# A change to a kernel

A Trainium2 kernel in raw Bass. Each change is traced through the code before it is run; then its result is given, and at the end why.

## The inputs

From the reference program:

~~~python
kernel_name = 'mk_gnn_ffn_d2_gnn_r8_30ad30'
~~~

The reference program's inputs, by name, type and shape:

~~~text
x: float32 [6250, 256]
src: int32 [100000]
dst: int32 [100000]
L0_gnn_W: float32 [256, 256]
L0_gnn_a_l: float32 [1, 4, 64]
L0_gnn_a_r: float32 [1, 4, 64]
L0_ffn_Wr: float32 [256, 8]
L0_ffn_br: float32 [8]
L0_ffn_W1: float32 [8, 256, 512]
L0_ffn_b1: float32 [8, 512]
L0_ffn_W2: float32 [8, 512, 256]
L0_ffn_b2: float32 [8, 256]
L0_ffn_gamma: float32 [256]
L0_ffn_beta: float32 [256]
L1_gnn_W1: float32 [512, 256]
L1_gnn_g1: float32 [512]
L1_gnn_b1: float32 [512]
L1_gnn_W2: float32 [256, 512]
L1_gnn_g2: float32 [256]
L1_gnn_b2: float32 [256]
L1_ffn_gate_w: float32 [256, 8]
L1_ffn_gate_b: float32 [8]
L1_ffn_w1: float32 [8, 256, 1024]
L1_ffn_b1: float32 [8, 1024]
L1_ffn_w2: float32 [8, 1024, 256]
L1_ffn_b2: float32 [8, 256]
~~~

## The kernel

This version passes the check below. Parts that the changes do not touch are left out, as marked.

~~~python
from contextlib import ExitStack
import concourse.bass as bass
from concourse import mybir
ALU = mybir.AluOpType
ACT = mybir.ActivationFunctionType
AX = mybir.AxisListType
F32 = mybir.dt.float32
F16 = mybir.dt.float16
I32 = mybir.dt.int32
P = 128
N = 6250
D = 256
TILES = 49
NP = TILES * P
PADS = NP - N
UNROLL = 7
GROUPS = TILES // UNROLL
E = 100000
# ... lines 19 to 25 stand in the diff
F0, X0 = 512, 8
F1, X1 = 1024, 8
CAP0 = 977.0
CAP = 977
IC = 512
SLOTS = 1024
EPS = 1e-5
assert E == EP * EC and (E + TILES * (P - 1)) // P < ET
class Ctx:
    pass
def groups(eng, body):
    with eng.Fori(0, GROUPS // 2) as i:
# ... lines 38 to 42 left out
def setup(nc, c, ctx, x):
    sb = lambda name, shape, dt: ctx.enter_context(nc.sbuf_tensor(name, shape, dt))
    c.iota = sb("iota", [P, ET], F32)
    c.iota16 = sb("iota16", [P, ET], F16)
# ... lines 47 to 55 left out
    c.headsel = sb("headsel", [4, HEADS, P], F32)
    made = nc_sem(nc, c, "consts_made")
    copied = nc_sem(nc, c, "x_copied")
    with nc.Block() as block:
        @block.gpsimd
        def _(pool):
            nc.gpsimd.iota(c.iota[:, :], [[1, ET]], base=0, channel_multiplier=0,
                           allow_small_or_imprecise_dtypes=True).then_inc(made, 1)
            nc.gpsimd.iota(c.iota16[:, :], [[1, ET]], base=0, channel_multiplier=0,
# ... lines 65 to 72 left out
        def _(dve):
# ... lines 74 to 78 left out
            for h in range(HEADS):
# ... lines 80 to 82 left out
        def _(sp):
            sp.dma_start(c.x0[0:N, :], x[:, :]).then_inc(copied, 16)
            sp.wait_ge(made, 7)
            sp.dma_start(c.x0[N:NP, :], c.zeros[0:PADS, 0:D]).then_inc(copied, 16)
            sp.dma_start(c.slots_in[0:X1 * SLOTS, :].rearrange("(p r) d -> p r d", p=P),
                         c.zeros[:, 0:D].unsqueeze(1).broadcast_to([P, X1 * SLOTS // P, D])).then_inc(copied, 16)
            sp.wait_ge(copied, 48)
# ... lines 90 to 96 left out
def skewed(eng, stages, total, u):
    for t in range(u):
        for lag, body in stages:
            if t >= lag:
                body(t - lag, (t - lag) % u, (t - lag) // u)
    with eng.Fori(1, total // u) as i:
        for k in range(u):
            for lag, body in stages:
                body(i * u + (k - lag), (k - lag) % u, i - 1 if k < lag else i)
    for t in range(total, total + max(lag for lag, _ in stages)):
        for lag, body in stages:
            if t - lag < total:
                body(t - lag, (t - lag) % u, (t - lag) // u)
def sort_edges(nc, c, src, dst):
    c.phase = "sort"
    sem = lambda name: nc_sem(nc, c, name)
    place_ready, onehot, paid, spread, placed, unpacked = (
        sem(s) for s in "place_ready onehot paid spread placed unpacked".split())
    cleared, emptied_table, positioned, copied, passed, returned = (
        sem(s) for s in "cleared emptied_table positioned copied passed returned".split())
    sent = [sem(f"sent{s}") for s in range(4)]
    loaded = {"dst": sem("loaded_dst"), "src": sem("loaded_src")}
    split, counted, summed, based, ended, table, masked, scanned, picked, gathered_pos, usedhit, pos_whole = (
        {t: sem(f"{s}_{t}") for t in ("dst", "src")}
        for s in ("split counted summed based ended table masked scanned picked gathered_pos usedhit "
                  "pos_whole").split())
    U = 4
    B = 10
    HC = EC // 2
    with ExitStack() as ctx:
        sb = lambda name, shape, dt: ctx.enter_context(nc.sbuf_tensor(f"sort_{name}", shape, dt))
        ps = lambda name, shape: ctx.enter_context(nc.psum_tensor(f"sort_{name}", shape, F32))
# ... lines 129 to 140 left out
        ge = sb("ge", [TILES, ET], F32)
        lo1 = sb("lo1", [EP, U, P], F16)
        l12 = sb("l12", [EP, U, 2, P], F16)
        hot = sb("hot", [EP, U, ET], F16)
        dlo, dhi = sb("dlo", [EP, U, P], F16), sb("dhi", [EP, U, TILES], F16)
        u1, u2, u3 = (sb(n, [P, ET], I32) for n in ("u1", "u2", "u3"))
        trio = sb("trio", [EP, 3, EC], I32)
        few = sb("few", [EP, 4, B, 3], I32)
        back = sb("back", [P, ET, 2], I32)
        accs = [ps("acc1", [P, 2, 512]), ps("acc2", [P, 2, 512])]
        psd, pss = ps("psd", [P, 512]), ps("pss", [P, 512])
        ps_pos = ps("pos", [P, 2, 512])
# ... lines 153 to 155 left out
        def _(sp):
# ... lines 157 to 159 left out
            sp.wait_ge(cleared, 1)
# ... lines 161 to 165 left out
        def _(pool):
            pool.memset(back[:, :, :], 0).then_inc(cleared, 1)
            pool.wait_ge(emptied_table, 16)
            pool.wait_ge(positioned, 3)
            def batch(i, s):
                pool.sem_inc(passed, 1)
                pool.tensor_copy(few[:, s, :, :].rearrange("p b w -> p w b"),
                                 trio[:, :, bass.ds((4 * i + s) * B, B)]).then_inc(copied, 1)
                pool.wait_ge(copied, 4 * i + s + 1)
                pool.sem_inc(passed, 1)
                for k in range(B):
                    pool.indirect_dma_start(out=c.slots_dst[:, :], in_=few[:, s, k, 1:3], in_offset=None,
                                            out_offset=bass.IndirectOffsetOnAxis(ap=few[:, s, k, 0:1], axis=0)
# ... lines 179 to 181 left out
            with pool.Fori(1, EC // (4 * B)) as i:
# ... lines 183 to 188 left out
        def dve_positions(dve, t, bucket_of):
            n = [0]
            def step(ins):
                ins.then_inc(split[t], 1)
                n[0] += 1
                dve.wait_ge(split[t], n[0])
# ... lines 195 to 213 left out
            with dve.Fori(0, TILES) as b:
# ... lines 215 to 222 left out
            step(dve.tensor_tensor(inc[:, :], inc[:, :], nt[:, :], ALU.subtract))
# ... lines 224 to 231 left out
            dve.wait_ge(table[t], 1)
# ... lines 233 to 243 left out
            with dve.Fori(0, TILES // 2) as i:
# ... lines 245 to 253 left out
            if t == "dst":
                step(dve.tensor_scalar(cum[:, :], plo[:, :], float(ET), None, ALU.mult))
# ... lines 256 to 258 left out
        def _(dve):
            dve_positions(dve, "dst", c.buc_d)
            dve_positions(dve, "src", c.buc_s)
            def factors(t, k, turn):
# ... lines 263 to 269 left out
            skewed(dve, [(0, factors)], EC, U)
# ... lines 271 to 281 left out
            step(dve.tensor_tensor(c.idx_s[:, 0:ET], u3[:, :], u2[:, :], ALU.subtract))
            step(dve.tensor_copy(c.deg[:, :], psd[:, 0:TILES]))
            dve.wait_ge(returned, 17)
            step(dve.tensor_scalar(c.idx_d[:, 0:ET], back[:, :, 0], -1.0, float(ZROW), ALU.mult, ALU.add))
            step(dve.tensor_scalar(c.loc_d[:, :], back[:, :, 1], -1.0, None, ALU.add))
            step(dve.tensor_scalar(c.idx_d[:, ET:ET + 4], u2[:, 0:4], 0.0, None, ALU.mult))
            step(dve.tensor_scalar(c.idx_s[:, ET:ET + 4], u2[:, 0:4], 0.0, None, ALU.mult))
        @block.scalar
        def _(act):
            def pay(t, k, turn):
                act.wait_ge(place_ready, t + 1)
                act.wait_ge(spread, t + 1)
                nc.scalar.activation(l12[:, k, 0, :], lo1[:, k, :], ACT.Copy, scale=pay1[:, bass.ds(t, 1)])
                nc.scalar.activation(l12[:, k, 1, :], lo1[:, k, :], ACT.Copy, scale=pay2[:, bass.ds(t, 1)]
                                     ).then_inc(paid, 1)
            skewed(act, [(0, pay)], EC, U)
        def pe_positions(pe, t):
# ... lines 299 to 311 left out
            last.then_inc(table[t], 1)
# ... lines 313 to 320 left out
            with pe.Fori(0, TILES // 2) as i:
# ... lines 322 to 329 left out
        def _(pe):
# ... lines 331 to 338 left out
            def place(t, k, turn):
# ... lines 340 to 347 left out
            skewed(pe, [(0, place)], EC, U)
# ... lines 349 to 353 left out
def normalise(dve, sem, rooted, g, x, out, st, mean, rstd, var, done=0):
# ... lines 355 to 361 left out
        last = dve.bn_stats(st[:, k, :], x[:, k, :])
    step(last)
    step(dve.tensor_tensor(mean[:, :], st[:, :, 1], st[:, :, 4], ALU.add))
    step(dve.tensor_tensor(tmp[:, :], st[:, :, 1], st[:, :, 4], ALU.subtract))
# ... lines 366 to 372 left out
    for k in range(UNROLL):
        last = dve.tensor_scalar(out[:, k, :], x[:, k, :], mean[:, k:k + 1], rstd[:, k:k + 1], ALU.subtract,
# ... lines 375 to 378 left out
def root(pool, c, sem, rooted, passed, g, rstd, var, done=0):
# ... lines 380 to 385 left out
def project_heads(nc, c, W, a_l, a_r):
    c.phase = "heads"
    sem = lambda name: nc_sem(nc, c, name)
    wloaded, rooted, lnstep, normed, turned, xt_made, projected, evac, passed = (
        sem(s) for s in "wloaded rooted lnstep normed turned xt_made projected evac passed".split())
    xin, stored = [sem("xin0"), sem("xin1")], [sem("stored0"), sem("stored1")]
    with ExitStack() as ctx:
        sb = lambda name, shape, dt: ctx.enter_context(nc.sbuf_tensor(f"heads_{name}", shape, dt))
        ps = lambda name, shape: ctx.enter_context(nc.psum_tensor(f"heads_ps_{name}", shape, F32))
# ... lines 395 to 401 left out
        pst, psh = ps("pst", [P, 2, 512]), ps("psh", [P, 2, 512])
        block = ctx.enter_context(nc.Block())
        @block.sync
        def _(sp):
            sp.dma_start(w[:, :, 0:D], W.rearrange("(k p) d -> p k d", p=P)).then_inc(wloaded, 16)
# ... lines 407 to 416 left out
        def _(dve):
# ... lines 418 to 424 left out
            for k in range(2):
                for j in range(2):
                    step(dve.tensor_tensor(prod[:, :], w[:, k, 0:D], al[:, j, :], ALU.mult))
                    at = D + 4 * (1 - j)
                    step(dve.tensor_reduce(w[:, k, at:at + 4], prod[:, :].rearrange("p (h d) -> p h d", h=HEADS),
                                           AX.X, ALU.add))
            base = n[0]
            def body(g, s, j):
                dve.wait_ge(xin[s], 16 * j + 16)
                dve.wait_ge(turned, g * UNROLL + UNROLL)
# ... lines 435 to 438 left out
        def _(act):
# ... lines 440 to 443 left out
            def body(g, s, j):
                act.wait_ge(stored[s], 32 * j + 32)
                for k in range(UNROLL):
                    t, q = g * UNROLL + k, (s + k) % 2
                    act.wait_ge(turned, t + 15)
                    act.wait_ge(projected, t + 1)
                    nc.scalar.copy(xt[:, q, :, :], pst[:, q, 0:2 * P]).then_inc(xt_made, 1)
                    act.wait_ge(projected, t + 3)
                    nc.scalar.copy(ht[:, s, k, :], psh[:, q, 0:D + 4])
                    nc.scalar.copy(c.hlm[:, bass.ds(t * 8, 4)], psh[:, q, D + 4:D + 8]).then_inc(evac, 1)
                act.wait_ge(evac, g * UNROLL + UNROLL + 2)
                act.dma_start(rows(c.t_h, g, D + 4), ht[:, s, :, :]).then_inc(stored[s], 16)
# ... lines 456 to 460 left out
        def _(pe):
            pe.sem_inc(turned, 14)
            pe.sem_inc(projected, 2)
            pe.wait_ge(lnstep, 8)
            def body(g, s, j):
                pe.wait_ge(normed, g + 3)
                for k in range(UNROLL):
                    t, q = g * UNROLL + k, (s + k) % 2
                    pe.wait_ge(xt_made, t + 1)
                    for b in range(2):
                        last = pe.transpose(pst[:, q, b * P:(b + 1) * P], xn[:, s, k, b * P:(b + 1) * P], c.ident[:, :])
                    last.then_inc(turned, 1)
                    pe.wait_ge(xt_made, t + 3)
                    pe.wait_ge(evac, t + 1)
                    for b in range(2):
                        last = pe.matmul(psh[:, q, 0:D + 8], xt[:, q, b, :], w[:, b, :], start=(b == 0), stop=(b == 1))
                    last.then_inc(projected, 1)
            groups(pe, body)
# ... lines 479 to 498 stand in the diff
def neighbour_max(nc, c):
    c.phase = "nmax"
    R = 4
# ... lines 502 to 508 stand in the diff
        few = sb("few", [P, 4, 4], I32)
        hr = sb("hr", [P, RING, 4], F32)
        oh = sb("oh", [P, RING, P], F32)
        diag = sb("diag", [P, R, HEADS, P], F32)
        pen = sb("pen", [P, R, P], F32)
        junk = sb("junk", [P, HEADS, P], F32)
        tmax = sb("tmax", [P, R, 4], F32)
        best = sb("best", [P, TILES * 4], F32)
        tmp = sb("tmp", [P, TILES, 4], F32)
        ps_oh, ps_all = ps("oh", [P, R, 512]), ps("all", [P, R, 512])
        block = ctx.enter_context(nc.Block())
        @block.gpsimd
        def _(pool):
            gather_rows(pool, c.idx_s, few, c.t_hr, hr, gathered, spread, copied, passed)
        @block.tensor
        def _(pe):
            pe.sem_inc(turned, RING)
# ... lines 526 to 532 stand in the diff
                pe.wait_ge(diag_act, t + 1)
                pe.wait_ge(diag_dve, t + 1)
                pe.wait_ge(reduced, t + 1)
                pe.matmul(ps_all[:, k % R, :], c.ones[:, :], diag[:, k % R, :, :].rearrange("p h e -> p (h e)"),
                          start=True, stop=True).then_inc(spread, 1)
            skewed(pe, [(0, turn), (1, every_node)], ET, RING)
        @block.scalar
# ... lines 540 to 546 stand in the diff
                last.then_inc(diag_act, 1)
            def penalty(t, k, turn_):
                act.wait_ge(turned, t + RING + 1)
                act.wait_ge(reduced, t + 1)
                nc.scalar.activation(pen[:, k % R, :], ps_oh[:, k % R, 0:P], ACT.Copy, bias=LOW, scale=-LOW
                                     ).then_inc(pen_made, 1)
            skewed(act, [(0, penalty), (0, diagonal)], ET, RING)
        @block.vector
# ... lines 555 to 567 stand in the diff
            def reduce(t, k, turn_):
# ... lines 569 to 581 stand in the diff
                                                    1.0, LOW, ALU.add, ALU.max, tmax[:, q, h:h + 1])
                last.then_inc(reduced, 1)
# ... lines 584 to 595 stand in the diff
            dve.wait_ge(cleared, 2)
            dve.scalar_tensor_tensor(out=hl[:, :, 4:8], in0=tmp[:, :, :], scalar=0.2, in1=tmp[:, :, :], op0=ALU.mult,
                                     op1=ALU.max).then_inc(cleared, 1)
            dve.wait_ge(cleared, 3)
# ... lines 600 to 693 stand in the diff
    sem = lambda name: nc_sem(nc, c, name)
    rooted, lnstep, summed, normed, used, passed, counted, allsummed = (
        sem(s) for s in "rooted lnstep summed normed used passed counted allsummed".split())
    xin, stored = [sem("xin0"), sem("xin1")], [sem("stored0"), sem("stored1")]
    with ExitStack() as ctx:
        sb = lambda name, shape, dt: ctx.enter_context(nc.sbuf_tensor(f"close_{name}", shape, dt))
        x, x1, xn = (sb(n, [P, 2, UNROLL, D], F32) for n in ("x", "x1", "xn"))
        den = sb("den", [P, UNROLL, HEADS], F32)
        ln = ln_buffers(sb)
        pcol = ctx.enter_context(nc.psum_tensor("close_pcol", [P, 2, 512], F32))
# ... lines 704 to 714 left out
        def _(dve):
            dve.sem_inc(summed, 2)
            def body(g, s, j):
                acc = c.acc[:, bass.ds(g * (UNROLL * W), UNROLL * W)].rearrange("p (k w) -> p k w", w=W)
                att = acc[:, :, 0:D].rearrange("p k (h d) -> p k h d", h=HEADS)
                dve.tensor_scalar(den[:, :, :], acc[:, :, D:W], 1e-30, None, ALU.max).then_inc(counted, 1)
# ... lines 721 to 723 left out
                dve.tensor_tensor(att, att, den[:, :, :].unsqueeze(3).broadcast_to([P, UNROLL, HEADS, HD]), ALU.mult
# ... lines 725 to 764 left out
def choose_experts(nc, c, Wr, br):
    c.phase = "choose"
    sem = lambda name: nc_sem(nc, c, name)
    loaded, step, given, expd = (sem(s) for s in "loaded step given expd".split())
    with ExitStack() as ctx:
        sb = lambda name, shape, dt: ctx.enter_context(nc.sbuf_tensor(f"choose_{name}", shape, dt))
        wr, brow = sb("wr", [P, 2, X0], F32), sb("brow", [P, X0], F32)
# ... lines 772 to 777 left out
        def _(sp):
            sp.dma_start(wr[:, :, :], Wr.rearrange("(k p) e -> p k e", p=P)).then_inc(loaded, 16)
            sp.dma_start(brow[:, :], br.rearrange("(a e) -> a e", a=1).broadcast_to([P, X0])).then_inc(loaded, 16)
        @block.tensor
        def _(pe):
            pe.wait_ge(loaded, 32)
            pe.wait_ge(step, 2)
            for b in range(2):
                last = pe.matmul(plog[:, 0:X0], mean[:, b, :], wr[:, b, :], start=(b == 0), stop=(b == 1))
            last.then_inc(given, 1)
        @block.scalar
        def _(act):
            act.wait_ge(expd, 1)
            nc.scalar.activation(e[:, :], v[:, :], ACT.Exp).then_inc(given, 1)
            act.wait_ge(expd, 2)
            nc.scalar.activation(e[:, :], v[:, :], ACT.Exp).then_inc(given, 1)
            act.wait_ge(expd, 3)
            nc.scalar.activation(two[:, 2:3], two[:, 0:1], ACT.Exp).then_inc(given, 1)
        @block.vector
        def _(dve):
# ... lines 798 to 802 left out
            def softmax(nth):
                do(dve.tensor_reduce(one[:, 0:1], v[:, :], AX.X, ALU.max))
                do(dve.tensor_scalar(v[:, :], v[:, :], one[:, 0:1], None, ALU.subtract))
# ... lines 806 to 820 left out
            for m in range(2):
# ... lines 822 to 826 left out
                do(dve.tensor_tensor(w[:, :], w[:, :], eq[:, :], ALU.subtract))
            do(dve.tensor_copy(c.chosen[0:1, :], one[0:1, 4:6]))
            do(dve.tensor_tensor(two[:, 0:1], one[:, 3:4], one[:, 2:3], ALU.subtract))
# ... lines 830 to 834 left out
def experts0(nc, c, W1, b1, W2, b2, gamma, beta):
# ... lines 836 to 838 left out
    sem = lambda name: nc_sem(nc, c, name)
    (wloaded, wready, rooted, lnstep, turned, xt_made, hidden, gelued, mixed, emptied, passed, step, out) = (
        sem(s) for s in ("wloaded wready rooted lnstep turned xt_made hidden gelued mixed emptied passed step "
                         "out").split())
    xin, stored = [sem("xin0"), sem("xin1")], [sem("stored0"), sem("stored1")]
    with ExitStack() as ctx:
        sb = lambda name, shape, dt: ctx.enter_context(nc.sbuf_tensor(f"experts0_{name}", shape, dt))
        ps = lambda name, shape: ctx.enter_context(nc.psum_tensor(f"experts0_ps_{name}", shape, F32))
# ... lines 847 to 857 left out
        pst, psh, psy = ps("t", [P, 2, 512]), ps("h", [P, 2, 512]), ps("y", [P, 2, 512])
# ... lines 859 to 880 left out
        def _(pe):
            pe.sem_inc(hidden, 2)
            pe.wait_ge(wready, 1)
            def body(g, s, j):
                pe.wait_ge(xin[s], 32 * j + 32)
                for k in range(UNROLL):
# ... lines 887 to 890 left out
                    last.then_inc(turned, 1)
# ... lines 892 to 909 left out
        def _(act):
# ... lines 911 to 915 left out
            def body(g, s, j):
                act.wait_ge(hidden, g * (4 * FC) + 2)
                for k in range(UNROLL):
                    act.wait_ge(turned, g * UNROLL + k + 1)
                    nc.scalar.copy(xt[:, :, k * P:(k + 1) * P],
# ... lines 921 to 971 left out
def prepare_conv(nc, c):
    c.phase = "prep"
    sem = lambda name: nc_sem(nc, c, name)
    rooted, lnstep, normed, passed, step, powd = (sem(s) for s in "rooted lnstep normed passed step powd".split())
    xin, stored = [sem("xin0"), sem("xin1")], [sem("stored0"), sem("stored1")]
    with ExitStack() as ctx:
        sb = lambda name, shape, dt: ctx.enter_context(nc.sbuf_tensor(f"prep_{name}", shape, dt))
# ... lines 979 to 1017 left out
                dis = c.dis[:, bass.ds(g * UNROLL, UNROLL)].unsqueeze(2).broadcast_to([P, UNROLL, D])
                dve.tensor_tensor(xs[:, s], xn[:, s], dis, ALU.mult).then_inc(step, 1)
                dve.wait_ge(step, 2 * g + 4)
                dve.sem_inc(passed, 1)
                dve.tensor_copy(c.acc[:, bass.ds(g * (UNROLL * D), UNROLL * D)],
                                xs[:, s].rearrange("p k d -> p (k d)")).then_inc(step, 1)
                dve.wait_ge(step, 2 * g + 5)
                dve.sem_inc(normed, 1)
            groups(dve, body)
def aggregate(nc, c, tag, table):
# ... lines 1028 to 1034 stand in the diff
        oh = ctx.enter_context(nc.sbuf_tensor(f"{tag}_oh", [P, RING, P], F32))
        ps_sum = ctx.enter_context(nc.psum_tensor(f"{tag}_sum", [P, 4, 512], F32))
        block = ctx.enter_context(nc.Block())
        @block.gpsimd
        def _(pool):
            gather_rows(pool, c.idx_d, few, table, sent, gathered, scattered, copied, passed)
        @block.tensor
        def _(pe):
# ... lines 1043 to 1050 stand in the diff
            skewed(pe, [(0, scatter)], ET, RING)
        @block.vector
        def _(dve):
            dve.sem_inc(added, 4)
            def hots(t, k, turn_):
                if k % 4 == 0:
                    dve.wait_ge(scattered, t + 4)
                    one_hots(dve, c, c.loc_d, oh, t, k).then_inc(oh_made, 1)
            def add(t, k, turn_):
                b = dve.value_load(c.buc_d[0:1, bass.ds(t, 1)], min_val=0, max_val=TILES - 1)
                dve.wait_ge(scattered, t + RING + 1)
                dve.wait_ge(added, t + 4)
                here = c.acc[:, bass.ds(b * D, D)]
                dve.tensor_tensor(here, here, ps_sum[:, k % 4, 0:D], ALU.add).then_inc(added, 1)
            skewed(dve, [(0, hots), (3, add)], ET, RING)
            dve.wait_ge(added, ET + 4)
def conv_hidden(nc, c, W1t, g1, b1, W2t):
# ... lines 1068 to 1071 left out
    sem = lambda name: nc_sem(nc, c, name)
    (wloaded, scaled, turned, xt_made, hidden, statted, kept, passed, step, rooted, relued, sent, emptied, out) = (
        sem(s) for s in ("wloaded scaled turned xt_made hidden statted kept passed step rooted relued sent emptied "
                         "out").split())
    stored = [sem("stored0"), sem("stored1")]
    with ExitStack() as ctx:
        sb = lambda name, shape, dt: ctx.enter_context(nc.sbuf_tensor(f"conv_{name}", shape, dt))
        ps = lambda name, shape: ctx.enter_context(nc.psum_tensor(f"conv_ps_{name}", shape, F32))
# ... lines 1080 to 1088 left out
        pst, psh = ps("t", [P, 2, 512]), ps("h", [P, 4, 512])
        with nc.Block() as block:
# ... lines 1091 to 1099 left out
            def _(dve):
                dve.sem_inc(turned, 14)
                def body(g, s, j):
                    acc = c.acc[:, bass.ds(g * (UNROLL * D), UNROLL * D)].rearrange("p (k d) -> p k d", d=D)
                    dis = c.dis[:, bass.ds(g * UNROLL, UNROLL)].unsqueeze(2).broadcast_to([P, UNROLL, D])
                    dve.wait_ge(turned, g * UNROLL + 14)
                    dve.tensor_tensor(ag[:, :, :], acc, dis, ALU.mult).then_inc(scaled, 1)
                    for m in range(2 * FC):
                        f, half = m // 2, m % 2
                        n = LAST if isinstance(g, int) and half else NH
# ... lines 1110 to 1114 left out
            def _(act):
                act.sem_inc(xt_made, 2)
                act.sem_inc(kept, 4)
                def body(g, s, j):
                    act.wait_ge(hidden, g * (2 * FC) + 4)
                    for k in range(UNROLL):
                        act.wait_ge(turned, g * UNROLL + k + 15)
                        nc.scalar.copy(xt[:, :, k * P:(k + 1) * P],
                                       pst[:, (s + k) % 2, 0:2 * P].rearrange("p (b n) -> p b n", b=2)).then_inc(xt_made, 1)
                    for m in range(2 * FC):
                        f, half = m // 2, m % 2
                        act.wait_ge(hidden, g * (2 * FC) + m + 5)
                        nc.scalar.copy(y1[:, f, bass.ds(g * (UNROLL * P) + half * NH, NH)], psh[:, m % 4, 0:NH]
# ... lines 1128 to 1130 left out
            def _(pe):
                pe.sem_inc(hidden, 4)
                pe.wait_ge(wloaded, 64)
                def body(g, s, j):
                    pe.wait_ge(scaled, g + 1)
                    for k in range(UNROLL):
# ... lines 1137 to 1140 left out
                        last.then_inc(turned, 1)
# ... lines 1142 to 1150 left out
        psy = ps("y", [P, 2, 512])
# ... lines 1152 to 1157 left out
        def _(dve):
# ... lines 1159 to 1171 left out
            do(dve.tensor_tensor(coef[:, 4, :], gb[:, 1, :], coef[:, 3, :], ALU.subtract))
# ... lines 1173 to 1198 left out
        def _(act):
            act.wait_ge(step, 5)
            def body(g, s, j):
                act.wait_ge(sent, g * UNROLL + 1)
                for f in range(FC):
                    last = nc.scalar.activation(hid[:, f, :], y1[:, f, bass.ds(g * (UNROLL * P), UNROLL * P)], ACT.Relu,
                                                bias=coef[:, 4, f:f + 1], scale=coef[:, 2, f:f + 1])
# ... lines 1206 to 1219 left out
def close_conv(nc, c, g2, b2, gate_w, gate_b):
    c.phase = "closeconv"
    sem = lambda name: nc_sem(nc, c, name)
    (loaded, scaled, meaned, squared, used, varied, step, rooted, lnstep, passed, normed, turned, xt_made, given,
     taken, done2) = (sem(s) for s in ("loaded scaled meaned squared used varied step rooted lnstep passed normed "
                                       "turned xt_made given taken done2").split())
    xin, stored = [sem("xin0"), sem("xin1")], [sem("stored0"), sem("stored1")]
    with ExitStack() as ctx:
        sb = lambda name, shape, dt: ctx.enter_context(nc.sbuf_tensor(f"closeconv_{name}", shape, dt))
        ps = lambda name, shape: ctx.enter_context(nc.psum_tensor(f"closeconv_ps_{name}", shape, F32))
# ... lines 1230 to 1233 left out
        ps_m, ps_v = ps("m", [P, 512]), ps("v", [P, 512])
        with nc.Block() as block:
# ... lines 1236 to 1243 left out
            def _(pe):
# ... lines 1245 to 1255 left out
                def add_squares(g, s, j):
                    pe.wait_ge(squared, g + 1)
                    for k in range(UNROLL):
                        real = vones if isinstance(g, int) and k == UNROLL - 1 else c.ones
# ... lines 1260 to 1268 left out
            def _(dve):
# ... lines 1270 to 1277 left out
                def scale(g, s, j):
# ... lines 1279 to 1284 left out
                groups(dve, scale)
# ... lines 1286 to 1289 left out
                def square(g, s, j):
                    dve.wait_ge(used, g + GROUPS + 1)
                    dve.tensor_tensor(view(g), view(g), wide, ALU.subtract).then_inc(done2, 1)
# ... lines 1293 to 1305 left out
        pst, psg = ps("t", [P, 2, 512]), ps("g", [P, 2, 512])
# ... lines 1307 to 1319 left out
        def _(dve):
# ... lines 1321 to 1323 left out
            def body(g, s, j):
# ... lines 1325 to 1330 left out
                dve.wait_ge(turned, g * UNROLL + UNROLL)
# ... lines 1332 to 1346 left out
        def _(act):
# ... lines 1348 to 1350 left out
            def body(g, s, j):
# ... lines 1352 to 1354 left out
                for k in range(UNROLL):
                    act.wait_ge(turned, g * UNROLL + k + 15)
                    nc.scalar.copy(xt[:, (s + k) % 2], pst[:, (s + k) % 2, 0:2 * P].rearrange("p (b n) -> p b n", b=2)
# ... lines 1358 to 1362 left out
        def _(pe):
            pe.sem_inc(turned, 14)
            def body(g, s, j):
                pe.wait_ge(normed, g + 3)
                for k in range(UNROLL):
# ... lines 1368 to 1371 left out
                    last.then_inc(turned, 1)
# ... lines 1373 to 1378 left out
def route(nc, c):
    c.phase = "route"
    sem = lambda name: nc_sem(nc, c, name)
    step, given, peed = (sem(s) for s in "step given peed".split())
    T8 = TILES * X1
    with ExitStack() as ctx:
        sb = lambda name, shape, dt: ctx.enter_context(nc.sbuf_tensor(f"route_{name}", shape, dt))
        p, e, oh, inc, tot, before, tmp = (sb(n, [P, T8], F32) for n in "p e oh inc tot before tmp".split())
        mx, sm, pm, idx, pos, kept, to, node = (sb(n, [P, TILES], F32) for n in "mx sm pm idx pos kept to node".split())
# ... lines 1388 to 1397 left out
        def _(act):
            act.wait_ge(given, 1)
            nc.scalar.activation(e[:, :], p[:, :], ACT.Exp).then_inc(peed, 1)
        @block.tensor
        def _(pe):
            pe.wait_ge(given, 2)
            pe.matmul(ps1[:, 0:T8], c.below[:, :], oh[:, :], start=True, stop=True)
            pe.matmul(ps2[:, 0:T8], c.ones[:, :], oh[:, :], start=True, stop=True).then_inc(peed, 1)
        @block.vector
        def _(dve):
# ... lines 1408 to 1413 left out
            do(dve.tensor_tensor(te(p), te(c.logit), w8(mx), ALU.subtract))
# ... lines 1415 to 1420 left out
            do(dve.tensor_tensor(te(oh), te(p), w8(pm), ALU.is_lt))
            eight = c.iota[:, 0:X1].unsqueeze(1).broadcast_to([P, TILES, X1])
            do(dve.tensor_scalar(oh[:, :], oh[:, :], 100.0, None, ALU.mult))
            do(dve.tensor_tensor(te(tmp), te(oh), eight, ALU.add))
            do(dve.tensor_reduce(idx[:, :], te(tmp), AX.X, ALU.min))
            do(dve.tensor_tensor(te(oh), w8(idx), eight, ALU.is_equal))
            do(dve.tensor_scalar(oh[:, T8 - X1:T8], oh[:, T8 - X1:T8], c.valid[:, 0:1], None, ALU.mult))
# ... lines 1428 to 1434 left out
            do(dve.tensor_tensor(before[:, :], inc[:, :], tot[:, :], ALU.subtract))
            do(dve.tensor_tensor(te(tmp), before[:, :].rearrange("p (e t) -> p t e", e=X1), te(ps1[:, 0:T8]), ALU.add))
            do(dve.tensor_tensor(tmp[:, :], tmp[:, :], oh[:, :], ALU.mult))
# ... lines 1438 to 1447 left out
            do(dve.tensor_tensor(to[:, :], pos[:, :], node[:, :], ALU.subtract))
            do(dve.tensor_tensor(to[:, :], to[:, :], kept[:, :], ALU.mult))
            do(dve.tensor_tensor(c.put[:, :], to[:, :], node[:, :], ALU.add))
def dispatch(nc, c):
    c.phase = "dispatch"
    sem = lambda name: nc_sem(nc, c, name)
    copied, passed, free = (sem(s) for s in "copied passed free".split())
    xin, sent = [sem("xin0"), sem("xin1")], [sem("sent0"), sem("sent1")]
    with ExitStack() as ctx:
        sb = lambda name, shape, dt: ctx.enter_context(nc.sbuf_tensor(f"dispatch_{name}", shape, dt))
        x = sb("x", [P, 2, UNROLL, D], F32)
        few = sb("few", [P, 2, UNROLL], I32)
# ... lines 1460 to 1467 left out
        def _(pool):
            pool.sem_inc(free, 2)
            def send(g, s, j):
                pool.wait_ge(xin[s], 16 * j + 16)
                pool.sem_inc(passed, 1)
                pool.tensor_copy(few[:, s, :], c.put[:, bass.ds(g * UNROLL, UNROLL)]).then_inc(copied, 1)
                pool.wait_ge(copied, g + 1)
                pool.sem_inc(passed, 1)
                for k in range(UNROLL):
                    pool.indirect_dma_start(out=c.slots_in[:, :], in_=x[:, s, k, :], in_offset=None,
                                            out_offset=bass.IndirectOffsetOnAxis(ap=few[:, s, k:k + 1], axis=0)
# ... lines 1479 to 1482 left out
def experts1(nc, c, w1, b1, w2, b2):
# ... lines 1484 to 1487 left out
    sem = lambda name: nc_sem(nc, c, name)
    (turned, xt_made, hidden, relued, mixed, emptied, wfree, yfree, passed) = (
        sem(s) for s in "turned xt_made hidden relued mixed emptied wfree yfree passed".split())
    loaded, stored = [sem("loaded0"), sem("loaded1")], [sem("stored0"), sem("stored1")]
    with ExitStack() as ctx:
        sb = lambda name, shape, dt: ctx.enter_context(nc.sbuf_tensor(f"experts1_{name}", shape, dt))
        ps = lambda name, shape: ctx.enter_context(nc.psum_tensor(f"experts1_ps_{name}", shape, F32))
# ... lines 1495 to 1500 left out
        pst, psh, psy = ps("t", [P, 2, 512]), ps("h", [P, 2, 512]), ps("y", [P, 2, 512])
        block = ctx.enter_context(nc.Block())
        def experts(eng, body):
            with eng.Fori(0, X1 // 2) as i:
# ... lines 1505 to 1520 left out
        def _(pe):
            pe.sem_inc(hidden, 2)
            pe.sem_inc(mixed, 1)
            def body(e, s, j):
                pe.wait_ge(loaded[s], 80 * j + 80)
                for k in range(TC):
# ... lines 1527 to 1530 left out
                    last.then_inc(turned, 1)
# ... lines 1532 to 1549 left out
        def _(act):
            act.sem_inc(xt_made, 2)
            act.sem_inc(relued, 2)
            def body(e, s, j):
                act.wait_ge(loaded[s], 80 * j + 80)
                act.wait_ge(hidden, e * (2 * FC) + 2)
                for k in range(TC):
                    act.wait_ge(turned, e * TC + k + 1)
                    nc.scalar.copy(xt[:, :, k * P:(k + 1) * P],
# ... lines 1559 to 1594 left out
def combine(nc, c, out):
    c.phase = "combine"
    BIG = 3.4028234663852886e38
    sem = lambda name: nc_sem(nc, c, name)
    copied, passed, summed, step = (sem(s) for s in "copied passed summed step".split())
    xin, got, stored = ([sem(f"{n}0"), sem(f"{n}1")] for n in ("xin", "got", "stored"))
    with ExitStack() as ctx:
        sb = lambda name, shape, dt: ctx.enter_context(nc.sbuf_tensor(f"combine_{name}", shape, dt))
# ... lines 1603 to 1605 left out
        few = sb("few", [P, 2, UNROLL], I32)
# ... lines 1607 to 1615 left out
        def _(pool):
            def fetch(g, s, j):
                pool.wait_ge(summed, g + 1)
                pool.sem_inc(passed, 1)
                pool.tensor_copy(few[:, s, :], c.take[:, bass.ds(g * UNROLL, UNROLL)]).then_inc(copied, 1)
                pool.wait_ge(copied, g + 1)
                pool.sem_inc(passed, 1)
                for k in range(UNROLL):
                    pool.indirect_dma_start(out=y[:, s, k * D:(k + 1) * D], out_offset=None, in_=c.slots_out[:, :],
                                            in_offset=bass.IndirectOffsetOnAxis(ap=few[:, s, k:k + 1], axis=0)
# ... lines 1626 to 1654 left out
        def _(act):
            act.sem_inc(stored[0], 16)
            act.sem_inc(stored[1], 16)
            def store(g, s, j):
                act.wait_ge(summed, g + 3)
                if isinstance(g, int):
# ... lines 1661 to 1671 left out
def build(nc, a, out):
    c = Ctx()
    with ExitStack() as ctx:
# ... lines 1675 to 1677 left out
        sb = lambda name, shape, dt: ctx.enter_context(nc.sbuf_tensor(name, shape, dt))
        c.x0, c.x1, c.xn1, c.x2, c.xn2, c.x3, c.xn3, c.t_x = (
            dram(name, [NP, D]) for name in ("x0", "x1", "xn1", "x2", "xn2", "x3", "xn3", "t_x"))
        c.t_h, c.t_hr = dram("t_h", [NP, D + 4]), dram("t_hr", [NP, 4])
# ... lines 1682 to 1704 left out
        with ExitStack() as conv:
            c.acc = conv.enter_context(nc.sbuf_tensor("acc_conv", [P, TILES * D], F32))
# ... lines 1707 to 1742 left out
~~~

## The check

Each version is built for the chip and then run in the instruction-level simulator with its race detector on. The run must end, and the outputs must be finite and agree with the reference within bounds. A version can fail by a data race, a semaphore race, a deadlock, NaN or inf, wrong values, a read of memory that it has not written, or a refusal by the build. The simulator fills memory that was never written with NaN and refuses most reads of bytes that still belong to an earlier tile.

## Change 1, to the kernel above

~~~diff
--- before.py
+++ after.py
@@ -19,7 +19,7 @@
 EP, EC = 125, 800
 ET = 832
 HALF = ET // 2
-RING = 8
+RING = 16
 HEADS, HD = 4, 64
 ZROW = NP - 1
 LOW = -3.0e38
@@ -479,20 +479,26 @@
 def gather_rows(pool, idx, few, table, ring, gathered, freed, copied, passed):
     def indices(batch, at):
         pool.tensor_copy(few[:, at, :], idx[:, bass.ds(batch * 4, 4)]).then_inc(copied, 1)
-    indices(0, 0)
-    with pool.Fori(0, ET // 16) as i:
+    def turn(i):
         for h in range(4):
             n = 4 * i + h
+            if h == 3:
+                pool.wait_ge(gathered[0], 64 * i + 64)
+            elif not isinstance(i, int):
+                pool.wait_ge(gathered[h + 1], 64 * i)
             pool.wait_ge(freed, n * 4 + 4)
             pool.sem_inc(passed, 1)
             indices(n + 1, (h + 1) % 4)
             pool.wait_ge(copied, n + 1)
             pool.sem_inc(passed, 1)
             for k in range(4):
-                slot = 4 * (h % 2) + k
-                pool.indirect_dma_start(out=ring[:, slot, :], out_offset=None, in_=table[:, :],
+                pool.indirect_dma_start(out=ring[:, 4 * h + k, :], out_offset=None, in_=table[:, :],
                                         in_offset=bass.IndirectOffsetOnAxis(ap=few[:, h, k:k + 1], axis=0)
-                                        ).then_inc(gathered[slot], 16)
+                                        ).then_inc(gathered[h], 16)
+    indices(0, 0)
+    turn(0)
+    with pool.Fori(1, ET // RING) as i:
+        turn(i)
 def one_hots(dve, c, local, oh, t, k):
     return dve.tensor_tensor(oh[:, k:k + 4, :], c.iota[:, 0:P].unsqueeze(1).broadcast_to([P, 4, P]),
                              local[:, bass.ds(t, 4)].unsqueeze(2).broadcast_to([P, 4, P]), ALU.is_equal)
@@ -502,7 +508,7 @@
     sem = lambda name: nc_sem(nc, c, name)
     copied, passed, oh_made, turned, pen_made, diag_act, diag_dve, spread, reduced, bested, cleared = (
         sem(s) for s in "copied passed oh_made turned pen_made diag_act diag_dve spread reduced bested cleared".split())
-    gathered = [sem(f"gathered{k}") for k in range(RING)]
+    gathered = [sem(f"gathered{k}") for k in range(RING // 4)]
     with ExitStack() as ctx:
         sb = lambda name, shape, dt: ctx.enter_context(nc.sbuf_tensor(f"nmax_{name}", shape, dt))
         ps = lambda name, shape: ctx.enter_context(nc.psum_tensor(f"nmax_ps_{name}", shape, F32))
@@ -526,7 +532,7 @@
             pe.sem_inc(spread, RING)
             def turn(t, k, turn_):
                 if k % 4 == 0:
-                    pe.wait_ge(oh_made, 2 * turn_ + k // 4 + 1)
+                    pe.wait_ge(oh_made, 4 * turn_ + k // 4 + 1)
                 pe.wait_ge(pen_made, t + 1)
                 pe.transpose(ps_oh[:, k % R, 0:P], oh[:, k, :], c.ident[:, :]).then_inc(turned, 1)
             def every_node(t, k, turn_):
@@ -540,7 +546,8 @@
         def _(act):
             act.sem_inc(pen_made, R)
             def diagonal(t, k, turn_):
-                act.wait_ge(gathered[k], 16 * turn_ + 16)
+                if k % 4 == 0:
+                    act.wait_ge(gathered[k // 4], 64 * turn_ + 64)
                 act.wait_ge(spread, t + RING - R + 1)
                 for h in range(3):
                     last = nc.scalar.activation(diag[:, k % R, h, :], c.ident[:, :], ACT.Copy, scale=hr[:, k, h:h + 1])
@@ -555,13 +562,15 @@
         def _(dve):
             dve.memset(best[:, :], LOW).then_inc(cleared, 1)
             dve.sem_inc(reduced, R)
+            dve.sem_inc(bested, R)
             dve.wait_ge(cleared, 1)
             def hots(t, k, turn_):
                 if k % 4 == 0:
                     dve.wait_ge(turned, t + 4)
                     one_hots(dve, c, c.loc_s, oh, t, k).then_inc(oh_made, 1)
             def diagonal(t, k, turn_):
-                dve.wait_ge(gathered[k], 16 * turn_ + 16)
+                if k % 4 == 0:
+                    dve.wait_ge(gathered[k // 4], 64 * turn_ + 64)
                 dve.wait_ge(spread, t + RING - R + 1)
                 dve.tensor_scalar(diag[:, k % R, 3, :], c.ident[:, :], hr[:, k, 3:4], None, ALU.mult
                                   ).then_inc(diag_dve, 1)
@@ -569,13 +578,8 @@
                 q = k % R
                 dve.wait_ge(spread, t + RING + 1)
                 dve.wait_ge(pen_made, t + R + 1)
-                if not isinstance(t, int):
-                    dve.wait_ge(reduced, t + R)
-                    dve.wait_ge(bested, t - R + 1)
-                elif t:
-                    dve.wait_ge(reduced, t + R)
-                    if t >= R:
-                        dve.wait_ge(bested, t - R + 1)
+                dve.wait_ge(reduced, t + R)
+                dve.wait_ge(bested, t + 1)
                 dve.sem_inc(passed, 1)
                 for h in range(HEADS):
                     last = dve.tensor_tensor_reduce(junk[:, h, :], pen[:, q, :], ps_all[:, q, h * P:(h + 1) * P],
@@ -584,12 +588,11 @@
             def keep(t, k, turn_):
                 b = dve.value_load(c.buc_s[0:1, bass.ds(t, 1)], min_val=0, max_val=TILES - 1)
                 dve.wait_ge(reduced, t + R + 1)
-                if not isinstance(t, int) or t:
-                    dve.wait_ge(bested, t)
+                dve.wait_ge(bested, t + R)
                 here = best[:, bass.ds(b * 4, 4)]
                 dve.tensor_tensor(here, here, tmax[:, k % R, :], ALU.max).then_inc(bested, 1)
             skewed(dve, [(0, hots), (1, diagonal), (3, reduce), (4, keep)], ET, RING)
-            dve.wait_ge(bested, ET)
+            dve.wait_ge(bested, ET + R)
             hl = c.hlm[:, :].rearrange("p (i e) -> p i e", e=8)
             dve.tensor_tensor(tmp[:, :, :], hl[:, :, 0:4], best[:, :].rearrange("p (i e) -> p i e", e=4),
                               ALU.add).then_inc(cleared, 1)
@@ -600,94 +603,104 @@
 def attend(nc, c):
     c.phase = "attend"
     W = D + 4
+    R = 4
     sem = lambda name: nc_sem(nc, c, name)
-    (freed, copied, passed, oh_made, oh_turned, oht_made, looked, scored, exped, weighted, scattered, added,
-     step, cleared) = (sem(s) for s in ("freed copied passed oh_made oh_turned oht_made looked scored exped weighted "
-                                        "scattered added step cleared").split())
-    gathered = [sem(f"gathered{k}") for k in range(RING)]
+    (copied, passed, oh_made, oh_turned, oht_made, looked, scored, exped, weighed_act, weighed_dve, scattered, added,
+     step, cleared) = (sem(s) for s in ("copied passed oh_made oh_turned oht_made looked scored exped weighed_act "
+                                        "weighed_dve scattered added step cleared").split())
+    gathered = [sem(f"gathered{k}") for k in range(RING // 4)]
     with ExitStack() as ctx:
         sb = lambda name, shape, dt: ctx.enter_context(nc.sbuf_tensor(f"attend_{name}", shape, dt))
         ps = lambda name, shape: ctx.enter_context(nc.psum_tensor(f"attend_ps_{name}", shape, F32))
         few = sb("few", [P, 4, 4], I32)
         rows_h = sb("rows", [P, RING, W], F32)
         oh = sb("oh", [P, RING, P], F32)
-        oht = sb("oht", [P, 2, P], F32)
-        sc = sb("sc", [P, 2, 3, 4], F32)
-        wr = sb("wr", [P, 2, W], F32)
-        ps_oh, ps_look, ps_sum = ps("oh", [P, 2, 512]), ps("look", [P, 2, 512]), ps("sum", [P, 2, 512])
+        oht = sb("oht", [P, R, P], F32)
+        sc = sb("sc", [P, R, 3, 4], F32)
+        wr = sb("wr", [P, R, W], F32)
+        ps_oh, ps_look, ps_sum = ps("oh", [P, 2, 512]), ps("look", [P, 2, 512]), ps("sum", [P, R, 512])
         block = ctx.enter_context(nc.Block())
         @block.gpsimd
         def _(pool):
-            gather_rows(pool, c.idx_s, few, c.t_h, rows_h, gathered, weighted, copied, passed)
+            gather_rows(pool, c.idx_s, few, c.t_h, rows_h, gathered, scattered, copied, passed)
         @block.tensor
         def _(pe):
-            pe.sem_inc(looked, 2)
+            pe.sem_inc(looked, R)
             pe.sem_inc(scattered, RING)
             def turn(t, k, turn_):
-                pe.wait_ge(oh_made, 2 * turn_ + k // 4 + 1)
+                if k % 4 == 0:
+                    pe.wait_ge(oh_made, 4 * turn_ + k // 4 + 1)
                 pe.wait_ge(oht_made, t + 1)
                 pe.transpose(ps_oh[:, k % 2, 0:P], oh[:, k, :], c.ident[:, :]).then_inc(oh_turned, 1)
             def look(t, k, turn_):
                 b = pe.value_load(c.buc_s[0:1, bass.ds(t, 1)], min_val=0, max_val=TILES - 1)
                 pe.wait_ge(oht_made, t + 3)
                 pe.wait_ge(scored, t + 1)
-                pe.matmul(ps_look[:, k % 2, 0:8], oht[:, k % 2, :], c.hlm[:, bass.ds(b * 8, 8)], start=True,
+                pe.matmul(ps_look[:, k % 2, 0:8], oht[:, k % R, :], c.hlm[:, bass.ds(b * 8, 8)], start=True,
                           stop=True).then_inc(looked, 1)
             def scatter(t, k, turn_):
-                pe.wait_ge(weighted, t + RING + 1)
+                pe.wait_ge(weighed_act, t + 1)
+                pe.wait_ge(weighed_dve, t + 1)
                 pe.wait_ge(added, t + 1)
-                pe.matmul(ps_sum[:, k % 2, 0:W], oh[:, k, :], wr[:, k % 2, :], start=True, stop=True
+                pe.matmul(ps_sum[:, k % R, 0:W], oh[:, k, :], wr[:, k % R, :], start=True, stop=True
                           ).then_inc(scattered, 1)
-            skewed(pe, [(0, turn), (1, look), (3, scatter)], ET, RING)
+            skewed(pe, [(0, turn), (5, scatter), (1, look)], ET, RING)
         @block.scalar
         def _(act):
             act.sem_inc(oht_made, 2)
-            act.sem_inc(weighted, RING)
+            act.sem_inc(exped, R)
             def turned(t, k, turn_):
                 act.wait_ge(oh_turned, t + 1)
                 act.wait_ge(looked, t + 1)
-                nc.scalar.copy(oht[:, k % 2, :], ps_oh[:, k % 2, 0:P]).then_inc(oht_made, 1)
+                nc.scalar.copy(oht[:, k % R, :], ps_oh[:, k % 2, 0:P]).then_inc(oht_made, 1)
+            def exponentials(t, k, turn_):
+                act.wait_ge(scored, t + 3)
+                act.wait_ge(scattered, t + RING - R + 1)
+                nc.scalar.activation(wr[:, k % R, D:W], sc[:, k % R, 2, :], ACT.Exp).then_inc(exped, 1)
             def weigh(t, k, turn_):
-                q = k % 2
-                act.wait_ge(scored, t + 3)
-                act.wait_ge(scattered, t + RING - 1)
-                nc.scalar.activation(wr[:, q, D:W], sc[:, q, 2, :], ACT.Exp).then_inc(exped, 1)
-                act.wait_ge(exped, t + 1)
-                for h in range(HEADS):
-                    last = nc.scalar.activation(wr[:, q, h * HD:(h + 1) * HD], rows_h[:, k, h * HD:(h + 1) * HD],
-                                                ACT.Copy, scale=wr[:, q, D + h:D + h + 1])
-                last.then_inc(weighted, 1)
-            skewed(act, [(0, turned), (2, weigh)], ET, RING)
+                act.wait_ge(exped, t + R + 1)
+                for h in range(3):
+                    last = nc.scalar.activation(wr[:, k % R, h * HD:(h + 1) * HD], rows_h[:, k, h * HD:(h + 1) * HD],
+                                                ACT.Copy, scale=wr[:, k % R, D + h:D + h + 1])
+                last.then_inc(weighed_act, 1)
+            skewed(act, [(0, turned), (3, exponentials), (4, weigh)], ET, RING)
         @block.vector
         def _(dve):
             dve.memset(c.acc[:, 0:TILES * W], 0.0).then_inc(cleared, 1)
             dve.sem_inc(scored, 2)
-            dve.sem_inc(added, 2)
+            dve.sem_inc(added, R)
             dve.wait_ge(cleared, 1)
             def hots(t, k, turn_):
                 if k % 4 == 0:
                     dve.wait_ge(scattered, t + 4)
                     one_hots(dve, c, c.loc_s, oh, t, k).then_inc(oh_made, 1)
             def score(t, k, turn_):
-                q = k % 2
-                dve.wait_ge(looked, t + 3)
-                dve.wait_ge(gathered[k], 16 * turn_ + 16)
-                dve.wait_ge(weighted, t + RING - 1)
-                dve.tensor_tensor(sc[:, q, 0, :], ps_look[:, q, 0:4], rows_h[:, k, D:W], ALU.add).then_inc(step, 1)
+                dve.wait_ge(looked, t + R + 1)
+                if k % 4 == 0:
+                    dve.wait_ge(gathered[k // 4], 64 * turn_ + 64)
+                dve.wait_ge(exped, t + 1)
+                dve.tensor_tensor(sc[:, k % R, 0, :], ps_look[:, k % 2, 0:4], rows_h[:, k, D:W], ALU.add
+                                  ).then_inc(step, 1)
+            def leaky(t, k, turn_):
                 dve.wait_ge(step, 2 * t + 1)
-                dve.scalar_tensor_tensor(out=sc[:, q, 1, :], in0=sc[:, q, 0, :], scalar=0.2, in1=sc[:, q, 0, :],
-                                         op0=ALU.mult, op1=ALU.max).then_inc(step, 1)
+                dve.scalar_tensor_tensor(out=sc[:, k % R, 1, :], in0=sc[:, k % R, 0, :], scalar=0.2,
+                                         in1=sc[:, k % R, 0, :], op0=ALU.mult, op1=ALU.max).then_inc(step, 1)
+            def stabilise(t, k, turn_):
                 dve.wait_ge(step, 2 * t + 2)
-                dve.tensor_tensor(sc[:, q, 2, :], sc[:, q, 1, :], ps_look[:, q, 4:8], ALU.subtract
+                dve.tensor_tensor(sc[:, k % R, 2, :], sc[:, k % R, 1, :], ps_look[:, k % 2, 4:8], ALU.subtract
                                   ).then_inc(scored, 1)
+            def weigh(t, k, turn_):
+                dve.wait_ge(exped, t + R + 1)
+                dve.tensor_scalar(wr[:, k % R, 3 * HD:D], rows_h[:, k, 3 * HD:D], wr[:, k % R, D + 3:W], None,
+                                  ALU.mult).then_inc(weighed_dve, 1)
             def add(t, k, turn_):
                 b = dve.value_load(c.buc_s[0:1, bass.ds(t, 1)], min_val=0, max_val=TILES - 1)
                 dve.wait_ge(scattered, t + RING + 1)
-                dve.wait_ge(added, t + 2)
+                dve.wait_ge(added, t + R)
                 here = c.acc[:, bass.ds(b * W, W)]
-                dve.tensor_tensor(here, here, ps_sum[:, k % 2, 0:W], ALU.add).then_inc(added, 1)
-            skewed(dve, [(0, hots), (1, score), (3, add)], ET, RING)
-            dve.wait_ge(added, ET + 2)
+                dve.tensor_tensor(here, here, ps_sum[:, k % R, 0:W], ALU.add).then_inc(added, 1)
+            skewed(dve, [(0, hots), (2, score), (4, weigh), (2, leaky), (6, add), (2, stabilise)], ET, RING)
+            dve.wait_ge(added, ET + R)
 def close_attention(nc, c):
     c.phase = "close"
     W = D + 4
@@ -1028,7 +1041,7 @@
     c.phase = tag
     sem = lambda name: nc_sem(nc, c, name)
     copied, passed, oh_made, scattered, added = (sem(s) for s in "copied passed oh_made scattered added".split())
-    gathered = [sem(f"gathered{k}") for k in range(RING)]
+    gathered = [sem(f"gathered{k}") for k in range(RING // 4)]
     with ExitStack() as ctx:
         few = ctx.enter_context(nc.sbuf_tensor(f"{tag}_few", [P, 4, 4], I32))
         sent = ctx.enter_context(nc.sbuf_tensor(f"{tag}_sent", [P, RING, D], F32))
@@ -1043,8 +1056,8 @@
             pe.sem_inc(scattered, RING)
             def scatter(t, k, turn_):
                 if k % 4 == 0:
-                    pe.wait_ge(oh_made, 2 * turn_ + k // 4 + 1)
-                pe.wait_ge(gathered[k], 16 * turn_ + 16)
+                    pe.wait_ge(oh_made, 4 * turn_ + k // 4 + 1)
+                    pe.wait_ge(gathered[k // 4], 64 * turn_ + 64)
                 pe.wait_ge(added, t + 1)
                 pe.matmul(ps_sum[:, k % 4, 0:D], oh[:, k, :], sent[:, k, :], start=True, stop=True
                           ).then_inc(scattered, 1)
~~~

### Trace

1. Hunks, in order.
- `RING` goes from 8 to 16. This sets the slots of `hr`, `rows_h`, `sent` and `oh`, the `skewed` unroll and the primes.
- `gather_rows`: batch n uses slots 4h..4h+3 and semaphore `gathered[h]` (64 per batch). It gains waits on `gathered`; turn 0 is peeled.
- `neighbour_max`: four `gathered` semaphores; `oh_made` count is 4 per turn; one gather wait per four edges; `bested` primed with R.
- `attend`: R=4 buffers `oht`, `sc`, `wr`, `ps_sum`; `weighted` splits into `weighed_act` and `weighed_dve`; stages and lags are new.
- `aggregate`: four semaphores and new counts.

2. Gather bounds. ET = 832 = 52·16. `turn(0)` covers n = 0..3, the loop i = 1..51 covers n = 4..207. At i=51, h=3 `indices(208, 0)` reads columns 832..835. `c.idx_s[:, ET:ET + 4]` and `c.idx_d[:, ET:ET + 4]` are written in the sort, so those columns exist and hold data.

3. Is a ring slot overwritten while in use? Batch n replaces edges 4n-16..4n-13. With a prime of 16, their last consumer brings `freed` to 16+4n-12 = 4n+4, which is `pool.wait_ge(freed, n * 4 + 4)`. n=0 needs 4 and n=3 needs 16, both covered by the prime; n=4 needs 20, so edges 0..3 are done.

4. Is `few` overwritten while an indirect DMA reads it? `indices(n + 1, (h + 1) % 4)` at h=0..2 replaces batch 4(i-1)+h+1, whose four DMAs bring `gathered[h+1]` to 64i, exactly the wait. At h=3 it replaces batch 4i, and the wait is `64 * i + 64` on `gathered[0]`. For i=0 and h<3 the slots are fresh. The copy precedes the DMAs through `copied` ≥ n+1: `indices(0, 0)` gives 1, and batch n's copy is number n+1.

5. Four DMAs share one semaphore, and the Trainium skill's DMA page warns that two in flight can fill each other's count. Can 64·turn+64 be met early? Waits stand only at multiples of 64, and round i+1 on `gathered[h]` is issued only after the pool itself has waited for 64(i+1) on it (step 4's waits, one turn earlier). Thus only the four DMAs of one batch compete, and the full 64 needs all of them. The final value, 52·64 = 3328, is near the sort's `sent` totals as far as its lines show.

6. `neighbour_max`. `hots` at t waits `turned` ≥ t+4, which is 16+(t-16)+4: the four old one-hots are transposed. `oh_made` ≥ 4·turn_+k//4+1: edge 16 needs 5, and batches 0..3 gave 4. The diagonals at k%4≠0 carry no gather wait, but the same engine has passed the wait at k%4==0 for the same batch, since each stage runs edges in order.

7. `bested` primed with R: `reduce` waits `bested` ≥ t+1 = 4+(t-4)+1, so `keep` of t-4 has read `tmax[:, q]`. For t=0..3 the prime is enough. `reduced` ≥ t+4 orders `junk`; t=0 needs 4, the prime. `keep` needs `bested` ≥ t+4, meaning the previous `keep`; the end is 832+4. On DVE, `keep` e-4 precedes `reduce` e in issue, so there is no cycle. Every increment of `bested` is DVE's own.

8. `attend` space. `ps_oh` 2, `ps_look` 2 and `ps_sum` 4 banks of 512 fp32 make 8 banks, 16 KiB per partition, the same total as `neighbour_max` already takes. SBUF grows by 8320 for `rows_h`, 4096 for `oh`, 1024 for `oht`, 2080 for `wr` and 96 for `sc`: about 15.3 KiB. The full total cannot be formed; the printed `acc` is 50,960 bytes beside 224 KiB.

9. PSUM and small buffers in `attend`. `turn` e needs `oht_made` ≥ e+1, prime 2: copy e-2 has left bank e%2. `look` e needs `scored` ≥ e+1: `stabilise` e-2 has left `ps_look` bank e%2, and `score` e-2 is earlier by `step`. `scatter` e needs `added` ≥ e+1, prime 4: add e-4 has left its `ps_sum` bank. `oht[:, k % R]` is rewritten after `looked` ≥ e+1, prime 4: look e-4.

10. Are `wr` and `sc` safe when two engines write `wr`? `exponentials` e waits for `scattered` ≥ e+13 = 16+(e-4)+1, so `scatter` e-4 is done; both weighs of e wait `exped` ≥ e+5, after that. ACT fills columns 0..191, DVE 192..255, the exponentials 256..259. `scatter` waits both new counters. `sc` is rewritten after `exped` ≥ e+1, exp e-4. DVE's scalar `wr[:, k % R, D + 3:W]` is one column, legal.

11. The `step` chain with interleaved stages: per step the order is score, weigh, leaky, add, stabilise. Before score e, `step` is 2e; leaky waits 2e+1, stabilise 2e+2. Since leaky e precedes score e+1, no other increment can meet them.

12. ACT's `weigh` has no gather wait: `exped` of e follows `scored` of e, and score's `gathered[k // 4]` wait precedes it. The rows return to the pool by `scattered`, which follows both weighs; score precedes them by `scored`. Closed on both ends.

13. Deadlock? At step t PE does turn t, scatter t-5, look t-1. Scatter t-5 needs ACT and DVE step t-1 (weigh t-5) and add t-9 of DVE step t-3; look t-1 needs copy t-1 of ACT step t-1 and stabilise t-3 of DVE step t-1. ACT step t needs turn t, the first item of PE step t, then stabilise t-3 (DVE t-1) and scatter t-7 (PE t-2). DVE step t needs look t-2 (PE t-1), exp t-4 (ACT t-1), scatter t-6 (PE t-1); its `hots` needs scatter t-13. Everything points backwards, apart from turn t after `hots` t, the first DVE item, and ACT's copy t after turn t. At t=16: `hots` needs `scattered` ≥ 20, edges 0..3, scattered by PE step 8. At the end, add 831 falls at t=837, and the epilogue runs t = 832..837. No cycle.

14. `aggregate`: `scatter` waits `4 * turn_ + k // 4 + 1` and the batch's 64 at k%4==0; `hots` `scattered` ≥ t+4 and `add` t+17 follow the prime of 16. `ps_sum` keeps four banks and `added` its prime of 4.

15. The unroll of 16 doubles the `value_load` calls per loop body. Whether the builder frees those registers is not printed, and the Trainium skill does not say; this remains a residual risk of a refusal.

16. Weighing: no fault is found. The riskiest new access is the shared 64-count with rewriting of `few`, closed by `pool.wait_ge(gathered[h + 1], 64 * i)` and its h=3 twin; next is DVE's write into `wr`, closed by `dve.wait_ge(exped, t + R + 1)`. The version is forecast to pass.

Verdict before the run: it passes the check (chance of passing: 86 in 100).

### Result

The version passed the check.

## Why change 1 passed

A near version failed with a data race:

~~~text
RaceCondition: Single-core race (core 0)
WRITE(nmax_few) without proper synchronization with prior op READ(nmax_few) that updates nmax_gathered0 to 16, but this WRITE only waited on nmax_gathered0 >= 0.
Prior Instruction I-1901 :  PL DMACopy out=[dt.float32@nmax_hr_set:[[64, 128], [1, 4]]] in=[dt.float32@t_hr_set:[[4, 6272], [1, 4]], dt.int32@nmax_few_set:[[16, 128], [1, 1]], R[Pool_last_index_1899]] queue=qPoolDynamic mode=Copy oob_is_err=True cce_op=AluOpType.bypass single_packet=False ant_dge_precooked=False  update:S[nmax_gathered0]+=16
[cut]
~~~

From that version to this one:

~~~diff
--- before.py
+++ after.py
@@ -480,8 +480,11 @@
     def indices(batch, at):
         pool.tensor_copy(few[:, at, :], idx[:, bass.ds(batch * 4, 4)]).then_inc(copied, 1)
-    indices(0, 0)
-    with pool.Fori(0, ET // RING) as i:
+    def turn(i):
         for h in range(4):
             n = 4 * i + h
+            if h == 3:
+                pool.wait_ge(gathered[0], 64 * i + 64)
+            elif not isinstance(i, int):
+                pool.wait_ge(gathered[h + 1], 64 * i)
             pool.wait_ge(freed, n * 4 + 4)
             pool.sem_inc(passed, 1)
@@ -490,8 +493,11 @@
             pool.sem_inc(passed, 1)
             for k in range(4):
-                slot = 4 * h + k
-                pool.indirect_dma_start(out=ring[:, slot, :], out_offset=None, in_=table[:, :],
+                pool.indirect_dma_start(out=ring[:, 4 * h + k, :], out_offset=None, in_=table[:, :],
                                         in_offset=bass.IndirectOffsetOnAxis(ap=few[:, h, k:k + 1], axis=0)
                                         ).then_inc(gathered[h], 16)
+    indices(0, 0)
+    turn(0)
+    with pool.Fori(1, ET // RING) as i:
+        turn(i)
 def one_hots(dve, c, local, oh, t, k):
     return dve.tensor_tensor(oh[:, k:k + 4, :], c.iota[:, 0:P].unsqueeze(1).broadcast_to([P, 4, P]),
~~~

The risky place is `few`. `indices(n + 1, (h + 1) % 4)` overwrites the indices of batch n-3, which indirect DMAs may still be reading.

With eight ring slots, `pool.wait_ge(freed, n * 4 + 4)` against a prime of 8 meant that batches up to n-2 had been consumed, hence gathered. With sixteen the same line reaches only batch n-4, so batch n-3 is uncovered.

The near version had no other wait there, and its message says so: a write of `nmax_few` against the read by I-1901, a DMA updating `nmax_gathered0`, with the write having "only waited on nmax_gathered0 >= 0". The writing instruction is not named; it is likely the `tensor_copy` in `indices`.

The passing version adds `pool.wait_ge(gathered[0], 64 * i + 64)` at h = 3 and `pool.wait_ge(gathered[h + 1], 64 * i)` for the other h. Each is the full count of the batch being replaced. `turn(0)` is peeled because at h = 0 to 2 nothing is replaced yet.

The deciding rule comes from the message: a rewrite by a compute instruction, like the `tensor_copy` here, needs proper synchronization with the DMA that reads the bytes, such as a wait on its full count. The Trainium skill's DMA page agrees that only the full count proves that a DMA is done. The same waits keep two batches from sharing one semaphore in flight.

On a chip. No chip run of this version is shown, and a pass in the simulator leaves that open.

The trace in hindsight. The forecast was right, and by the real cause: step 4 replays both waits with the correct batch numbers, and step 5 shows that 64 can be filled only by one batch.

One step is false in a detail. Step 5 places the waits "one turn earlier"; that holds for h = 0 only. For h = 1 to 3 the wait on `gathered[h]` stands in the same `turn`, at the preceding h. The conclusion stands.

Step 3's count, batches up to n-4 free, was recounted and is right; it is why `freed` no longer covers `few`, which the trace does not say.

Step 5's comparison with the sort's `sent` totals rests on left-out lines. The pass settles step 8's open space total and step 15's doubt about `value_load` registers: the build accepted both.

To carry over. When a ring fed by indirect DMAs is deepened, recount which batch the "slot free" wait still proves finished, and, where it no longer covers the batch whose indices are rewritten, check that the rewrite of the index buffer has proper synchronization with the DMAs that read it, such as a wait on their full count.
